# A change to a kernel

A Trainium2 kernel in raw Bass. Each change is traced through the code before it is run; then its result is given, and at the end why.

## The inputs

From the reference program:

~~~python
kernel_name = 'mk_gnn_resnorm_d2_gnn_r8_6564ee'
_drawn_inputs = setup_inputs
def setup_inputs(seed: int=0):
    np.random.seed(seed)
    _w = jnp.asarray
    def _rec_inputs():
        import jax
        import jax.numpy as jnp
        _gk = jax.random.key(seed)
        x = -0.000202 + 1 * jax.random.normal(jax.random.fold_in(_gk, 1), (12500, 256), jnp.float32)
        src = jax.random.randint(jax.random.fold_in(_gk, 2), (200000,), 0, 12500, jnp.int32)
        dst = jax.random.randint(jax.random.fold_in(_gk, 3), (200000,), 0, 12500, jnp.int32)
        _o = jnp.argsort(dst, stable=True)
        src = src[_o]
        dst = dst[_o]
        return (x, src, dst)
    x, src, dst = _rec_inputs()
    def _L0_gnn_setup():
        import jax, jax.numpy as jnp
        import numpy as np
        N_NODES = 3125
        N_EDGES = 50000
        D = 256
        key = jax.random.key(seed)
        k1, k2, k3, k4, k5 = jax.random.split(key, 5)
        feat = jax.random.normal(k1, (N_NODES, D), dtype=jnp.float32)
        src = jax.random.randint(k2, (N_EDGES,), 0, N_NODES, dtype=jnp.int32)
        dst = jax.random.randint(k3, (N_EDGES,), 0, N_NODES, dtype=jnp.int32)
        a = float(np.sqrt(6.0 / (D + D)))
        W1 = jax.random.uniform(k4, (D, D), minval=-a, maxval=a, dtype=jnp.float32)
        W2 = jax.random.uniform(k5, (D, D), minval=-a, maxval=a, dtype=jnp.float32)
        b = jnp.zeros((D,), dtype=jnp.float32)
        return {'feat': feat, 'W1': W1, 'W2': W2, 'b': b, 'src': src, 'dst': dst}
    _L0_gnn_all = _L0_gnn_setup()
    _L0_gnn_in = {k: v for k, v in _L0_gnn_all.items() if k in ('W1', 'W2', 'b')}
    del _L0_gnn_all
    def _L1_gnn_setup():
        import jax, jax.numpy as jnp
        import numpy as np
        N_NODES = 12500
        N_EDGES = 200000
        IN_DIM = 256
        OUT_DIM = 256
        key = jax.random.key(seed)
        k1, k2, k3 = jax.random.split(key, 3)
        x = jax.random.normal(k1, (N_NODES, IN_DIM), dtype=jnp.float32)
        limit = 0.1 * np.sqrt(6.0 / (IN_DIM + OUT_DIM))
        W = jax.random.uniform(k2, (OUT_DIM, IN_DIM), dtype=jnp.float32, minval=-limit, maxval=limit)
        b = jnp.zeros((OUT_DIM,), dtype=jnp.float32)
        edge_index = jax.random.randint(k3, (2, N_EDGES), 0, N_NODES, dtype=jnp.int64)
        return {'x': x, 'W': W, 'b': b, 'edge_index': edge_index}
    _L1_gnn_all = _L1_gnn_setup()
    _L1_gnn_in = {k: v for k, v in _L1_gnn_all.items() if k in ('W', 'b')}
    del _L1_gnn_all
    return {'x': x, 'src': src, 'dst': dst, 'L0_gnn_W1': _L0_gnn_in['W1'], 'L0_gnn_W2': _L0_gnn_in['W2'], 'L0_gnn_b': _L0_gnn_in['b'], 'L1_gnn_W': _L1_gnn_in['W'], 'L1_gnn_b': _L1_gnn_in['b']}
def setup_inputs(seed=0):
    import zlib
    import numpy as np
    out = dict(_drawn_inputs(seed))
    spreads = {'L0_gnn_b': (0.0, 0.8), 'L1_gnn_b': (0.0, 0.1)}
    factors = {'L0_gnn_W2': 3.893}
    for name, (base, spread) in spreads.items():
        noise = np.random.default_rng([zlib.crc32(name.encode()), seed]).standard_normal(out[name].shape)
        drawn = base * np.exp(spread * noise) if base else spread * noise
        out[name] = jnp.asarray(drawn.astype(out[name].dtype))
    for name, factor in factors.items():
        out[name] = (out[name] * factor).astype(out[name].dtype)
    return out
~~~

## The kernel

This version passes the check below. Parts that the changes do not touch are left out, as marked.

~~~python
import concourse.bass as bass
from concourse import mybir
from contextlib import ExitStack
F32, BF16, I32 = mybir.dt.float32, mybir.dt.bfloat16, mybir.dt.int32
ALU = mybir.AluOpType
ACT = mybir.ActivationFunctionType
AX = mybir.AxisListType
P = 128
D = 256
KF = D // P
NODES = 12500
EDGES = 200000
NW = -(-NODES // P)
NPAD = NW * P
LAST_ROWS = NODES - (NW - 1) * P
ROUNDS = NW // 2
U = 32
TILES = ROUNDS * U
GT = 8
GR = U // GT
GROUPS = TILES // GT
DW = D + 1
PITCH = 264
ACC_W = NW + 1
BLOCKS = -(-TILES // P)
FULL_TILES = EDGES // P
LAST_EDGES = EDGES - FULL_TILES * P
LAST_BLOCK_TILES = TILES - (BLOCKS - 1) * P
PAD_SRC = NPAD - 1
PAD_DST = NODES
HB = 16
SB = 7
STEP_BATCHES = 69
STEP_TILES = 480
SRC_BATCHES = (TILES - STEP_TILES) // HB
HI = NW
GPB = P // GT
LAST_K = 1
FIND_K = 0
FIND_U = 8
TURN_U = 24
LAST_TURN_U = 18
LAST_MIX_U = 20
ENDS = ROUNDS - 1
AHEAD = 3
HOTS = 4
SUMS = 4
QT = U // 4
FINAL = -(-EDGES // P) - (ROUNDS - 1) * U
X_CHUNKS = [(w, w + 7) for w in range(0, NW, 7)]
KEPT = 6
KEPT_ROUNDS = ROUNDS - 2
KEPT_TILES = KEPT * KEPT_ROUNDS
UNIT = 3
KEPT_UNITS = KEPT_TILES // UNIT
UNITS = U * PITCH // (UNIT * D)
X_EVERY = 4
BASES_AT = 78
NAT_AT = NW * D - 4 * BLOCKS * P
KE = KEPT * P
DUMP = NPAD
LOOP_FIRST, LOOP_END = 2, ROUNDS - 1
def gnn(nc, x, src, dst, w1, w2, b0, wl, b1, out):
    table = [nc.dram_tensor("scaled_x", (NPAD, D), F32, kind="Internal").ap(),
             nc.dram_tensor("x1", (NPAD, D), F32, kind="Internal").ap()]
    kept = nc.dram_tensor("kept_rows", (KEPT_ROUNDS, P, KEPT * D), F32, kind="Internal").ap()
    base_dram = nc.dram_tensor("group_bases", (BLOCKS * GPB,), I32, kind="Internal").ap()
    sums_dram = [nc.dram_tensor(f"sums{n}", (NPAD + P, DW), F32, kind="Internal").ap() for n in range(2)]
    with ExitStack() as ctx:
        def sb(name, shape, dt=F32):
            return ctx.enter_context(nc.sbuf_tensor(name, shape, dt))
        def sem(name):
            return ctx.enter_context(nc.semaphore(name))
        big = sb("big", [P, ACC_W * DW])
        acc = big[:, :].rearrange("p (w f) -> p w f", w=ACC_W)
        x_all = big[:, 0:NW * D].rearrange("p (w f) -> p w f", w=NW)
        ring = sb("ring", [P, U, PITCH])
# ... lines 78 to 130 left out
        b0_s = sb("b0_s", [P, D])
        b1_s = sb("b1_s", [P, D])
        x_t = [sb(f"x_t{n}", [P, D]) for n in range(2)]
        a_t = [sb(f"a_t{n}", [P, 2, KF, P]) for n in range(2)]
        out_t = [sb(f"out_t{n}", [P, D]) for n in range(2)]
# ... lines 136 to 138 left out
        x_now = [x_t[n][:, :] for n in range(2)]
        x_last = [sums_space[:, n * D:(n + 1) * D] for n in range(2)]
        mask_last = sb("mask_last", [P, 2])
        wl_s = [a_t[n][:, 0, :, :] for n in range(2)]
        e = [sb(f"e{n}", [P, D]) for n in range(2)]
        step_rows = [e[n][:, 0:HI] for n in range(2)]
        scal = sb("scal", [P, 8])
        pair = [scal[:, 2 * n:2 * n + 2] for n in range(4)]
        stats = sb("stats", [P, 2, 6])
        mv = sb("mv", [P, 2, 2])
        banks = ctx.enter_context(nc.psum_tensor("banks", [P, 8, 512], F32))
        def group_sum(buf):
            return banks[:, buf, 0:DW]
        hist = banks[:, 4, 0:HI]
        step_sums = banks[:, 3, 0:HI]
        turned = [banks[:, 4 + s, :] for s in range(2)]
        project = [banks[:, 6, s * D:(s + 1) * D] for s in range(2)]
        project_last = [banks[:, 0, s * D:(s + 1) * D] for s in range(2)]
        found = banks[:, 4:6, 0:UNIT * NW].rearrange("p b (t n) -> p b t n", t=UNIT)
        lane_row = banks[:, 7, 0:P]
        consts_made = sem("consts_made")
        edges_loaded = [sem(f"edges_loaded{n}") for n in range(2)]
        edges_padded = sem("edges_padded")
        weights_loaded = sem("weights_loaded")
# ... lines 163 to 215 left out
        stored = [sem(f"stored{n}") for n in range(2)]
# ... lines 217 to 221 left out
        projected = sem("projected")
        square_ready = sem("square_ready")
# ... lines 224 to 239 left out
        def group_no(layer, i, k):
            return layer * GROUPS + i * GR + k
        def node_no(layer, m):
            return layer * ROUNDS + m
        @block.sync
        def _(sp):
# ... lines 246 to 259 left out
            def load_x_chunk(first, end):
                if end * D > NAT_AT:
                    sp.wait_ge(x_padded, 1)
                whole = min(end, NW - 1)
                sp.dma_start(x_all[:, first:whole, :],
                             x[first * P:whole * P, :].rearrange("(w p) f -> p w f", p=P)).then_inc(x_loaded, 16)
                if end == NW:
                    sp.dma_start(x_all[0:LAST_ROWS, NW - 1, :], x[(NW - 1) * P:NODES, :]).then_inc(x_loaded, 16)
            def load_weights():
                sp.dma_start(w1_s[:, :, :], w1.rearrange("(k p) n -> p k n", p=P)).then_inc(weights_loaded, 16)
                sp.dma_start(w2_s[:, :, :], w2.rearrange("(k p) n -> p k n", p=P)).then_inc(weights_loaded, 16)
                sp.dma_start(wl_s[0].rearrange("p a b -> p (a b)"), wl[0:P, :]).then_inc(weights_loaded, 16)
                sp.dma_start(wl_s[1].rearrange("p a b -> p (a b)"), wl[P:D, :]).then_inc(weights_loaded, 16)
                sp.dma_start(b0_s[:, :], b0.rearrange("(a n) -> a n", a=1).to_broadcast([P, D])).then_inc(weights_loaded, 16)
                sp.dma_start(b1_s[:, :], b1.rearrange("(a n) -> a n", a=1).to_broadcast([P, D])).then_inc(weights_loaded, 16)
            def pass_bases():
                sp.wait_ge(bases_made, 1)
                sp.dma_start(base_dram.rearrange("(b j) -> b j", b=BLOCKS), gmin_i[:, :]).then_inc(bases_stored, 16)
                sp.wait_ge(bases_stored, 16)
                sp.dma_start(base_row[:, :], base_dram.rearrange("(a n) -> a n", a=1)).then_inc(bases_loaded, 16)
            def store_kept(n):
                place, half = n % UNITS, n % (KEPT // UNIT)
                sp.wait_ge(early_in[place], 16 * UNIT * (n // UNITS + 1))
                sp.dma_start(kept[n * UNIT // KEPT, :, half * UNIT * D:(half + 1) * UNIT * D],
                             early[place]).then_inc(kept_out[place], 16)
# ... lines 285 to 292 left out
            def load_x(layer, m, w, s):
                if layer == 1:
                    rows = table[1][bass.ds(w * P, P), :]
                    sp.dma_start(x_t[s][:, :], rows).then_inc(x_in[s], 16)
                elif isinstance(w, int) and w == NW - 1:
                    sp.dma_start(x_t[s][0:LAST_ROWS, :], x[w * P:NODES, :]).then_inc(x_in[s], 16)
                else:
                    sp.dma_start(x_t[s][:, :], x[bass.ds(w * P, P), :]).then_inc(x_in[s], 16)
            def store(layer, m, w, s):
                sp.wait_ge(out_ready[s], node_no(layer, m) + 1)
                if layer == 0:
                    sp.dma_start(table[1][bass.ds(w * P, P), :], out_t[s][:, :]).then_inc(stored[s], 16)
                elif isinstance(w, int) and w == NW - 1:
                    sp.dma_start(out[w * P:NODES, :], out_t[s][0:LAST_ROWS, :]).then_inc(stored[s], 16)
                else:
                    sp.dma_start(out[bass.ds(w * P, P), :], out_t[s][:, :]).then_inc(stored[s], 16)
            def load_x_last(layer):
                first = (NW - 2) * P
                rows = table[1] if layer else x
                for n in range(2):
                    sp.wait_ge(x_in[n], 16 * (node_no(layer, ENDS - 1) + 1))
                sp.dma_start(x_last[0], rows[first:first + P, :]).then_inc(x_in[0], 16)
                sp.dma_start(x_last[1][0:LAST_ROWS, :], rows[first + P:NODES, :]).then_inc(x_in[1], 16)
            def next_pair(layer, m, last=False):
                sp.wait_ge(var_ready, node_no(layer, m) + 1)
                for s in range(0 if last else 2):
                    load_x(layer, m + 1, 2 * m + 2 + s, s)
                for s in range(2):
                    store(layer, m, 2 * m + s, s)
            def layer_end(layer):
                for s in range(2):
                    sp.wait_ge(stored[s], 16 * ((layer + 1) * ROUNDS + 1))
                if layer == 0:
                    sp.sem_inc(table1_whole, 1)
            def sum_rows(layer, s, w):
                sp.dma_start(sums_t[:, s, :], sums_dram[layer][bass.ds(w * P, P), :]).then_inc(sums_in, 16)
            def load_kept(i):
                sp.wait_ge(groups_done, group_no(0, i - 1, 0) + 1)
                sp.dma_start(ring[:, 0:KEPT, 0:D], kept[bass.ds(i - 1, 1), :, :].rearrange(
                    "a p (t f) -> p (a t) f", t=KEPT)).then_inc(kept_in, 16)
            def load_places(i):
                if not (isinstance(i, int) and i == 1):
                    sp.wait_ge(places_made, i - 1)
                sp.dma_start(place_src[:, :], src[bass.ds(i * U * P, KE)].rearrange("(a n) -> a n", a=1)
                             .to_broadcast([P, KE])).then_inc(places_in, 16)
            def middle_round(layer, i, kept_ahead=False, places_ahead=False):
                if kept_ahead:
                    load_kept(i + 1)
                if places_ahead:
                    load_places(i + 2)
                next_pair(layer, i - 1)
            sp.wait_ge(flag_made, 1)
            disordered = sp.value_load(flag[0:1, 0:1], min_val=0, max_val=1)
            with sp.If(disordered == 0):
# ... lines 347 to 349 left out
                for layer in range(2):
# ... lines 351 to 360 left out
                        middle_round(layer, i, layer == 0, layer == 0)
                    middle_round(layer, KEPT_ROUNDS - 1, layer == 0)
                    middle_round(layer, KEPT_ROUNDS)
                    load_x_last(layer)
                    next_pair(layer, ROUNDS - 2, last=True)
                    for s in range(2):
                        store(layer, ROUNDS - 1, NW - 2 + s, s)
                    layer_end(layer)
            with sp.Else():
                sp.wait_ge(acc_zeroed, 1)
                for n in range(2):
                    sp.dma_start(sums_dram[n][0:NPAD, :].rearrange("(p w) f -> p (w f)", p=P),
                                 big[:, 0:NW * DW]).then_inc(sums_zeroed, 16)
# ... lines 374 to 391 left out
        def _(g):
# ... lines 393 to 417 left out
            def gather_quarter(layer, i, q, end=U, first=0):
                g.wait_ge(idx_ready, (layer * ROUNDS + i) * 4 + q + 1)
                g.sem_inc(gather_turn, 1)
                for u in range(max(q * QT, first), min((q + 1) * QT, end)):
                    g.indirect_dma_start(ring[:, u, 0:D], None, table[layer],
                                         bass.IndirectOffsetOnAxis(ap=idx[:, u:u + 1], axis=0)).then_inc(rows_in[u], 16)
            def gather_kept(n):
                place, t = n // UNIT % UNITS, n % UNIT
                if t == 0 and n >= UNITS * UNIT:
                    g.wait_ge(kept_out[place], 16 * (n // (UNITS * UNIT)))
                tile = (n // KEPT + 1) * U + n % KEPT
                sources = first_src[:, n:n + 1] if n < KEPT else src_col[:, tile:tile + 1]
                g.indirect_dma_start(early[place][:, t * D:(t + 1) * D], None, x,
                                     bass.IndirectOffsetOnAxis(ap=sources, axis=0)).then_inc(early_in[place], 16)
            g.wait_ge(first_in, 16)
            for n in range(KEPT):
# ... lines 434 to 475 left out
        def _(act):
# ... lines 477 to 484 left out
            def step_batch(n, half, tiles=SB):
                act.wait_ge(steps_used, n + 1)
                act.sem_inc(act_turn, 1)
                for t in range(tiles):
                    for digit, (first, size) in enumerate(((0, P), (P, HI))):
                        last = nc.scalar.activation(steps[:, half, t, first:first + size], columns[:, 0:size], ACT.Sign,
                                                    bias=step_digits[:, digit, bass.ds(n * SB + t, 1)], scale=-1.0)
                last.then_inc(steps_made, 1)
# ... lines 493 to 510 left out
            act.wait_ge(w_turned, 1)
            nc.scalar.copy(wt_s[:, :, :], banks[:, 0, :].rearrange("p (k o) -> p k o", k=KF)).then_inc(w_copied, 1)
            for c, (first, end) in enumerate(X_CHUNKS):
                if c % 2 == 1:
# ... lines 515 to 518 left out
            def refill(layer, i, q):
                act.wait_ge(groups_done, group_no(layer, i, q) + 1)
                act.sem_inc(act_turn, 1)
                nc.scalar.copy(idx[:, q * QT:(q + 1) * QT],
                               src_col[:, bass.ds(i * U + U + q * QT, QT)]).then_inc(idx_ready, 1)
            def clear_sums(m):
                act.wait_ge(mixed, 2 * m + 2)
                act.sem_inc(act_turn, 1)
                nc.scalar.copy(acc[:, bass.ds(2 * m, 2), :],
                               zeros[:, :].unsqueeze(1).to_broadcast([P, 2, DW])).then_inc(acc_zeroed, 1)
            def take_sums(m, sums):
                act.sem_inc(act_turn, 1)
                nc.scalar.copy(halves[:, :, 0, :], sums[:, :, 0:D]).then_inc(sums_taken, 1)
            def take_turned(layer, m):
                parts = 2 if layer == 0 else 1
                for s in range(2):
                    act.wait_ge(halves_turned, 2 * node_no(layer, m) + s + 1)
                    if s == 0:
                        act.wait_ge(projected, 2 * node_no(layer, m) + 2)
                    act.sem_inc(act_turn, 1)
                    nc.scalar.copy(a_t[s][:, 0:parts, :, :].rearrange("p h k n -> p (h k n)"),
                                   turned[s][:, 0:parts * D]).then_inc(a_ready[s], 1)
            def roots(layer, m):
                if layer == 0:
                    act.wait_ge(square_ready, m + 1)
                    nc.scalar.activation(pair[2], pair[1], ACT.Sqrt).then_inc(norm_ready, 1)
                act.wait_ge(var_ready, node_no(layer, m) + 1)
                nc.scalar.activation(pair[3], mv[:, :, 1], ACT.Sqrt, bias=epsilon[:, 0:1]).then_inc(var_rooted, 1)
            def scale_kept(i):
                act.wait_ge(kept_in, 16 * i)
                act.sem_inc(act_turn, 1)
                act.wait_ge(r_kept_made, i)
                act.sem_inc(act_turn, 1)
                for u in range(KEPT):
                    last = nc.scalar.activation(ring[:, u, 0:D], ring[:, u, 0:D], ACT.Copy,
                                                scale=r_kept[:, bass.ds(i * KEPT + u, 1)])
                last.then_inc(kept_scaled, 1)
            def round_(layer, i, sums, ended, with_kept=False, last=False):
                if with_kept:
                    scale_kept(i)
                for q in range(4):
                    if sums and q == LAST_K + 1:
                        if layer == 0 and not last:
                            clear_sums(i - 1)
                        elif layer == 1:
                            act.wait_ge(groups_added, group_no(layer, i, LAST_K + 1) + SUMS)
                            take_sums(i - 1, acc[:, bass.ds(2 * i - 2, 2), :])
                    if sums and q == (LAST_K + 1 if last else GR - 1):
                        take_turned(layer, i - 1)
                    refill(layer, i, q)
                    if ended and q == 0:
                        roots(layer, i - 2)
            act.wait_ge(flag_made, 1)
            disordered = act.value_load(flag[0:1, 0:1], min_val=0, max_val=1)
            with act.If(disordered == 0):
                for c in range(len(X_CHUNKS)):
                    act.wait_ge(table_stored[c], 16)
                for layer in range(2):
# ... lines 577 to 581 left out
                        round_(layer, i, True, True, layer == 0)
                    round_(layer, ROUNDS - 1, True, True, last=True)
                    if layer == 1:
                        act.wait_ge(groups_added, 2 * GROUPS + SUMS)
                        take_sums(ENDS, acc[:, NW - 2:NW, :])
                    take_turned(layer, ENDS)
                    roots(layer, ENDS - 1)
                    if layer == 0:
                        for m in range(ENDS - 1, ROUNDS):
                            clear_sums(m)
                    roots(layer, ENDS)
            with act.Else():
                for layer in range(2):
                    with act.Fori(0, TILES) as t:
                        act.wait_ge(tile_over, layer * TILES + t + 1)
                        act.sem_inc(act_turn, 1)
                        nc.scalar.copy(idx[:, 0:1], src_col[:, bass.ds(t, 1)]).then_inc(one_idx_ready, 1)
                    with act.Fori(0, ROUNDS) as m:
                        if layer == 1:
                            act.wait_ge(sums_in, 32 * (node_no(layer, m) + 1))
                            take_sums(m, sums_t)
                        take_turned(layer, m)
                        roots(layer, m)
        @block.vector
        def _(v):
            def ordered():
                v.drain()
            def hot_batch(n, batch, half):
                v.wait_ge(hot_used, n + 1)
                for digit, hots, size in ((src_lo, lo_hot, P), (src_hi, hi_hot, HI)):
                    vals = digit[:, bass.ds(batch * HB, HB)]
                    last = nc.vector.tensor_tensor(hots[half], lane_row[:, 0:size].unsqueeze(1).to_broadcast([P, HB, size]),
                                                   vals.unsqueeze(2).to_broadcast([P, HB, size]), ALU.is_equal)
                last.then_inc(hot_made, 1)
# ... lines 616 to 624 left out
            nc.vector.tensor_reduce(bounds[:, 0, :], by_tile, AX.X, ALU.min)
            nc.vector.tensor_reduce(bounds[:, 1, :], by_tile, AX.X, ALU.max).then_inc(bounds_made, 1)
            v.wait_ge(edges_in_cols, 1)
            nc.vector.tensor_scalar(digit_t, src_col[:, 0:TILES], P - 1, None, ALU.bitwise_and)
# ... lines 629 to 660 left out
            nc.vector.tensor_tensor(step_rows[1][:, 0:1], step_sums[:, 0:1], step_rows[0][:, HI - 1:HI],
                                    ALU.add).then_inc(step_diffs_made, 1)
            v.wait_ge(counts_whole, 1)
            nc.vector.tensor_scalar(r[:, :], hist, 1.0, None, ALU.max).then_inc(degree_ready, 1)
            v.wait_ge(degree_rooted, 1)
            nc.vector.reciprocal(r[:, :], root[:, :]).then_inc(r_made, 1)
# ... lines 667 to 688 left out
            v.wait_ge(bad_summed, 1)
            nc.vector.tensor_scalar(flag[:, :], banks[0:1, 2, 0:1], 0.0, None, ALU.is_gt).then_inc(flag_made, 1)
            v.wait_ge(bases_loaded, 16)
            nc.vector.tensor_scalar(block_row[:, :], base_row[:, :], P - 1, None, ALU.bitwise_and)
# ... lines 693 to 708 left out
            def group_hot(first_tile, buf):
                rel = dst_rel[:, bass.ds(first_tile, GT)].unsqueeze(2).to_broadcast([P, GT, P])
                nc.vector.tensor_tensor(dst_hot[:, buf, :, :],
                                        lane_row.unsqueeze(1).to_broadcast([P, GT, P]),
                                        rel, ALU.is_equal).then_inc(dst_hot_made, 1)
            def make_places(i):
                v.wait_ge(places_in, 16 * i)
                nc.vector.tensor_scalar(place_src[:, :], place_src[:, :], P - 1, None, ALU.bitwise_and)
                ordered()
                nc.vector.tensor_scalar(place_hot[:, :], place_src[:, :], lane[:, 0:1], None,
                                        ALU.is_equal).then_inc(places_made, 1)
                shape = [P, 2, UNIT, NW]
                blocks = src_hi[:, bass.ds(i * U, KEPT)].rearrange("p (b t) -> p b t", b=2)
                nc.vector.tensor_tensor(block_hot, lane_row[:, 0:NW].unsqueeze(1).unsqueeze(1).to_broadcast(shape),
                                        blocks.unsqueeze(3).to_broadcast(shape), ALU.is_equal)
                ordered()
            def find_r(i):
                v.wait_ge(places_found, i)
                nc.vector.tensor_tensor(found, found, block_hot, ALU.mult)
                ordered()
                nc.vector.tensor_reduce(r_kept[:, bass.ds(i * KEPT, KEPT)].rearrange("p (b t) -> p b t", b=2), found, AX.X,
                                        ALU.add).then_inc(r_kept_made, 1)
            nc.vector.memset(big[:, NW * D:ACC_W * DW], 0.0)
            for c, (first, end) in enumerate(X_CHUNKS):
# ... lines 733 to 737 left out
            for place in range(UNITS):
                v.wait_ge(kept_out[place], 16 * len(range(place, KEPT_UNITS, UNITS)))
            nc.vector.memset(ring[:, :, D:DW], 1.0).then_inc(ring_ones, 1)
            def load_block(i, k):
                return v.value_load(block_row[0:1, bass.ds(i * GR + k, 1)], min_val=0, max_val=NW - 1)
            def add_group(layer, i, k, block):
                v.wait_ge(groups_done, group_no(layer, i, k) + 1)
                for n in range(2):
                    here = big[:, bass.ds((block + n) * DW, DW)]
                    last = nc.vector.scalar_tensor_tensor(here, group_sum(k % SUMS), here_mask[:, n, bass.ds(i * GR + k, 1)],
                                                          here, ALU.mult, ALU.add)
                last.then_inc(groups_added, 1)
            def mix(m, sums, xs=x_now, mask=pair[0], last=False):
                two = bass.ds(2 * m, 2)
                nc.vector.scalar_tensor_tensor(mask, sums[:, :, D], 0.0, r[:, two], ALU.is_gt, ALU.mult)
                if last:
                    v.wait_ge(halves_turned, 2 * m)
                for s in range(2):
                    v.wait_ge(x_in[s], 16 * (m + 1))
                    nc.vector.scalar_tensor_tensor(halves[:, s, 0, :], xs[s], root[:, bass.ds(2 * m + s, 1)],
                                                   sums[:, s, 0:D], ALU.mult, ALU.add)
                    nc.vector.tensor_tensor(halves[:, s, 1, :], xs[s], sums[:, s, 0:D],
                                            ALU.mult).then_inc(mixed, 1)
                ordered()
            def finish_sums(layer, m, sums, xs=x_now, mask=scal, results=project):
                for s in range(2):
                    v.wait_ge(stored[s], 16 * (node_no(layer, m) + 1))
                if layer == 0:
                    v.wait_ge(projected, 2 * m + 4)
                    for s in range(2):
                        nc.vector.scalar_tensor_tensor(e[s][:, :], results[s], mask[:, s:s + 1], b0_s[:, :],
                                                       ALU.mult, ALU.add)
                    ordered()
                    for s in range(2):
                        nc.vector.scalar_tensor_tensor(e[s][:, :], e[s][:, :], 0.01, e[s][:, :], ALU.mult, ALU.max)
                    ordered()
                    for s in range(2):
                        nc.vector.tensor_tensor_reduce(out=out_t[s][:, :], in0=e[s][:, :], in1=e[s][:, :], scale=1.0,
                                                       scalar=0.0, op0=ALU.mult, op1=ALU.add,
                                                       accum_out=scal[:, 2 + s:3 + s])
                    ordered()
                    v.sem_inc(square_ready, 1)
                else:
                    nc.vector.tensor_scalar(pair[0], sums[:, :, D], 1.0, None, ALU.add)
                    ordered()
                    nc.vector.reciprocal(pair[1], pair[0])
                    ordered()
                    nc.vector.tensor_tensor(pair[2], pair[1], sums[:, :, D], ALU.mult)
                    ordered()
                    for s in range(2):
                        v.wait_ge(x_in[s], 16 * (node_no(1, m) + 1))
                        nc.vector.scalar_tensor_tensor(e[s][:, :], b1_s[:, :], scal[:, 4 + s:5 + s], xs[s],
                                                       ALU.mult, ALU.add)
                    ordered()
                    v.wait_ge(projected, NW + 2 * m + 4)
                    for s in range(2):
                        nc.vector.scalar_tensor_tensor(out_t[s][:, :], results[s], scal[:, 2 + s:3 + s], e[s][:, :],
                                                       ALU.mult, ALU.add)
                    ordered()
            def moments(layer, m, xs=x_now):
                if layer == 0:
                    v.wait_ge(norm_ready, m + 1)
                    nc.vector.tensor_scalar(pair[2], pair[2], 1e-12, None, ALU.max)
                    ordered()
                    nc.vector.reciprocal(pair[0], pair[2])
                    ordered()
                    for s in range(2):
                        nc.vector.scalar_tensor_tensor(out_t[s][:, :], e[s][:, :], scal[:, s:s + 1], xs[s],
                                                       ALU.mult, ALU.add)
                    ordered()
                for s in range(2):
                    nc.vector.bn_stats(stats[:, s, :], out_t[s][:, :])
                ordered()
                for s in range(2):
                    nc.vector.bn_aggr(mv[:, s, :], stats[:, s, :])
                ordered()
                v.sem_inc(var_ready, 1)
            def norm(layer, m):
                v.wait_ge(var_rooted, node_no(layer, m) + 1)
                nc.vector.reciprocal(pair[3], pair[3])
                ordered()
                for s in range(2):
                    nc.vector.tensor_scalar(out_t[s][:, :], out_t[s][:, :], mv[:, s, 0:1], scal[:, 6 + s:7 + s],
                                            ALU.subtract, ALU.mult).then_inc(out_ready[s], 1)
                ordered()
            def round_(layer, i, sums, ended, find=False, last=False):
                block = load_block(i, 0)
                for k in range(GR):
                    first_tile = i * U + (k + AHEAD) * GT
                    if not last or k == 0:
                        group_hot(first_tile, (k + AHEAD) % HOTS)
                    if find and k == FIND_K:
                        make_places(i + 1)
                    if find and k == FIND_K + 1:
                        find_r(i + 1)
                    add_group(layer, i, k, block)
                    if k < GR - 1:
                        block = load_block(i, k + 1)
                    ordered()
                    if ended and k == 0:
                        finish_sums(layer, i - 2, acc[:, bass.ds(2 * i - 4, 2), :])
                        moments(layer, i - 2)
                    if ended and k == LAST_K:
                        norm(layer, i - 2)
                    if sums and k == LAST_K and layer == 0:
                        mix(i - 1, acc[:, bass.ds(2 * i - 2, 2), :])
            v.wait_ge(w_copied, 1)
            v.wait_ge(weights_loaded, 96)
            v.wait_ge(flag_made, 1)
            disordered = v.value_load(flag[0:1, 0:1], min_val=0, max_val=1)
            with v.If(disordered == 0):
                v.wait_ge(acc_zeroed_act, 1)
                ordered()
                for layer in range(2):
                    if layer == 1:
                        v.wait_ge(acc_zeroed, ROUNDS)
                    round_(layer, 0, False, False, layer == 0)
                    round_(layer, 1, True, False, layer == 0)
                    with v.Fori(2, KEPT_ROUNDS) as i:
                        round_(layer, i, True, True, layer == 0)
                    round_(layer, KEPT_ROUNDS, True, True)
                    round_(layer, ROUNDS - 1, True, True, last=True)
                    if layer == 0:
                        mix(ENDS, acc[:, NW - 2:NW, :], x_last, mask_last[:, :], last=True)
                    finish_sums(layer, ENDS - 1, acc[:, NW - 4:NW - 2, :])
                    moments(layer, ENDS - 1)
                    norm(layer, ENDS - 1)
                    finish_sums(layer, ENDS, acc[:, NW - 2:NW, :], x_last, mask_last, project_last)
                    moments(layer, ENDS, x_last)
                    norm(layer, ENDS)
                    if layer == 0:
                        for k in range(1, GR):
                            group_hot(TILES + (k - 1) * GT, (k + AHEAD) % HOTS)
            with v.Else():
                v.wait_ge(acc_zeroed_act, 1)
                ordered()
                v.sem_inc(acc_zeroed, 1)
                for layer in range(2):
                    with v.Fori(0, TILES) as t:
                        n = layer * TILES + t
                        v.wait_ge(tile_over, n + 1)
                        nc.vector.tensor_copy(scal[:, 5:6], dst_col[:, bass.ds(t, 1)]).then_inc(dcol_ready, 1)
                        ordered()
                        v.wait_ge(drow_spread, n + 1)
# ... lines 882 to 898 left out
                    with v.Fori(0, ROUNDS) as m:
                        v.wait_ge(sums_in, 32 * (node_no(layer, m) + 1))
                        if layer == 0:
                            mix(m, sums_t)
# ... lines 903 to 911 left out
            def turn_edges(n):
                pe.wait_ge(edges_float, n + 1)
                for b in range(BLOCKS):
                    rows = P if b < BLOCKS - 1 else LAST_BLOCK_TILES
                    last = nc.tensor.transpose(banks[:, 4 * n + b // 4, (b % 4) * P:(b % 4) * P + rows],
                                               nat[n][0:rows, b * P:(b + 1) * P], ident[0:rows, 0:rows])
                last.then_inc(edges_turned, 1)
            def hist_batch(n, half, first, last_one):
                pe.wait_ge(hot_made, n + 1)
                for t in range(HB):
                    last = nc.tensor.matmul(hist, lo_hot[half][:, t, :], hi_hot[half][:, t, :],
                                            start=first and t == 0, stop=last_one and t == HB - 1)
                last.then_inc(hot_used, 1)
            def step_batch(n, half, first, last_one, tiles=SB):
                pe.wait_ge(steps_made, n + 1)
                for t in range(tiles):
                    last = nc.tensor.matmul(step_sums, steps[:, half, t, 0:P], steps[:, half, t, P:P + HI],
                                            start=first and t == 0, stop=last_one and t == tiles - 1)
                last.then_inc(steps_used, 1)
# ... lines 931 to 938 left out
            def span(n, first):
                for half in range(2):
                    hist_batch(2 * n + half, half, first and half == 0, False)
                    step_batch(2 * n + half, half, first and half == 0, False)
# ... lines 943 to 960 left out
            def turn_halves(layer, m):
                for s in range(2):
                    if layer == 0:
                        pe.wait_ge(mixed, 2 * m + s + 1)
                    elif s == 0:
                        pe.wait_ge(sums_taken, m + 1)
                    for h in range(2 if layer == 0 else 1):
                        for k in range(KF):
                            place = (h * KF + k) * P
                            last = nc.tensor.transpose(turned[s][:, place:place + P], halves[:, s, h, k * P:(k + 1) * P],
                                                       ident[:, :])
                    last.then_inc(halves_turned, 1)
            def products(layer, m, results=project):
                weights = (w1_s, w2_s) if layer == 0 else (wt_s,)
                for s in range(2):
                    pe.wait_ge(a_ready[s], node_no(layer, m) + 1)
                    parts = [(a_t[s][:, h, k, :], w[:, k, :]) for h, w in enumerate(weights) for k in range(KF)]
                    for n, (left, right) in enumerate(parts):
                        last = nc.tensor.matmul(results[s], left, right, start=n == 0, stop=n == len(parts) - 1)
                    last.then_inc(projected, 1)
            def find_places(i):
                pe.wait_ge(places_made, i)
                for t in range(KEPT):
                    last = nc.tensor.matmul(found[:, t // UNIT, t % UNIT, :], place_hot[:, t * P:(t + 1) * P], r[:, :],
                                            start=True, stop=True)
                last.then_inc(places_found, 1)
            def round_(layer, i, finish, end=U, with_kept=False, find=False, last_one=False):
                for k in range(GR):
                    pe.wait_ge(dst_hot_made, group_no(layer, i, k) + 1)
                    pe.wait_ge(groups_added, group_no(layer, i, k) + 1)
                    tiles = range(k * GT, min((k + 1) * GT, end))
                    for u in tiles:
                        if with_kept and u < KEPT:
                            pe.wait_ge(kept_scaled, i)
                        elif u < KEPT:
                            rounds_before = (layer * 2 + i) if layer else (0 if isinstance(i, int) and i == 0 else 1)
                            pe.wait_ge(rows_in[u], 16 * (rounds_before + 1))
                        else:
                            rounds_before = layer * (ROUNDS if u < FINAL else ROUNDS - 1) + i
                            pe.wait_ge(rows_in[u], 16 * (rounds_before + 1))
                        last = nc.tensor.matmul(group_sum(k % SUMS), dst_hot[:, k % HOTS, u - k * GT, :], ring[:, u, 0:DW],
                                                start=u == tiles[0], stop=u == tiles[-1])
                        if u == tiles[-1]:
                            last.then_inc(groups_done, 1)
                        if find and u == FIND_U - 1:
                            find_places(i + 1)
                        if finish and u == (LAST_TURN_U if last_one else TURN_U) - 1:
                            if find:
                                pe.wait_ge(r_kept_made, i + 1)
                            turn_halves(layer, i - 1)
                        if finish and u == (LAST_MIX_U if last_one else U) - 1:
                            products(layer, i - 1)
# ... lines 1013 to 1042 left out
def same(ring):
    return ring[:, 2, 0:P]
_INS = ["x", "src", "dst", "L0_gnn_W1", "L0_gnn_W2", "L0_gnn_b", "L1_gnn_W", "L1_gnn_b"]
def kernel(**inputs):
# ... lines 1047 to 1052 left out
    for name in _INS:
        a = np.ascontiguousarray(inputs[name])
        arrays[f"in_{name}"] = a
        args.append(nc.dram_tensor(f"in_{name}", a.shape, mb.dt.from_np(a.dtype), kind="ExternalInput").ap())
    result = nc.dram_tensor("result", (NODES, D), mb.dt.float32, kind="ExternalOutput").ap()
# ... lines 1058 to 1061 left out
~~~

## The check

Each version is built for the chip and then run in the instruction-level simulator with its race detector on. The run must end, and the outputs must be finite and agree with the reference within bounds. A version can fail by a data race, a semaphore race, a deadlock, NaN or inf, wrong values, a read of memory that it has not written, or a refusal by the build. The simulator fills memory that was never written with NaN and refuses most reads of bytes that still belong to an earlier tile.

## Change 1, to the kernel above

~~~diff
--- before.py
+++ after.py
@@ -142,6 +142,10 @@
         wl_s = [a_t[n][:, 0, :, :] for n in range(2)]
         e = [sb(f"e{n}", [P, D]) for n in range(2)]
         step_rows = [e[n][:, 0:HI] for n in range(2)]
+        e_now = [e[n][:, :] for n in range(2)]
+        out_now = [out_t[n][:, :] for n in range(2)]
+        e_last = [ring[:, FINAL + n, 0:D] for n in range(2)]
+        out_last = [ring[:, FINAL + 2 + n, 0:D] for n in range(2)]
         scal = sb("scal", [P, 8])
         pair = [scal[:, 2 * n:2 * n + 2] for n in range(4)]
         stats = sb("stats", [P, 2, 6])
@@ -153,7 +157,7 @@
         step_sums = banks[:, 3, 0:HI]
         turned = [banks[:, 4 + s, :] for s in range(2)]
         project = [banks[:, 6, s * D:(s + 1) * D] for s in range(2)]
-        project_last = [banks[:, 0, s * D:(s + 1) * D] for s in range(2)]
+        project_last = [banks[:, s, 0:D] for s in range(2)]
         found = banks[:, 4:6, 0:UNIT * NW].rearrange("p b (t n) -> p b t n", t=UNIT)
         lane_row = banks[:, 7, 0:P]
         consts_made = sem("consts_made")
@@ -298,14 +302,14 @@
                     sp.dma_start(x_t[s][0:LAST_ROWS, :], x[w * P:NODES, :]).then_inc(x_in[s], 16)
                 else:
                     sp.dma_start(x_t[s][:, :], x[bass.ds(w * P, P), :]).then_inc(x_in[s], 16)
-            def store(layer, m, w, s):
+            def store(layer, m, w, s, rows=out_now):
                 sp.wait_ge(out_ready[s], node_no(layer, m) + 1)
                 if layer == 0:
-                    sp.dma_start(table[1][bass.ds(w * P, P), :], out_t[s][:, :]).then_inc(stored[s], 16)
+                    sp.dma_start(table[1][bass.ds(w * P, P), :], rows[s]).then_inc(stored[s], 16)
                 elif isinstance(w, int) and w == NW - 1:
-                    sp.dma_start(out[w * P:NODES, :], out_t[s][0:LAST_ROWS, :]).then_inc(stored[s], 16)
+                    sp.dma_start(out[w * P:NODES, :], rows[s][0:LAST_ROWS, :]).then_inc(stored[s], 16)
                 else:
-                    sp.dma_start(out[bass.ds(w * P, P), :], out_t[s][:, :]).then_inc(stored[s], 16)
+                    sp.dma_start(out[bass.ds(w * P, P), :], rows[s]).then_inc(stored[s], 16)
             def load_x_last(layer):
                 first = (NW - 2) * P
                 rows = table[1] if layer else x
@@ -364,7 +368,7 @@
                     load_x_last(layer)
                     next_pair(layer, ROUNDS - 2, last=True)
                     for s in range(2):
-                        store(layer, ROUNDS - 1, NW - 2 + s, s)
+                        store(layer, ROUNDS - 1, NW - 2 + s, s, out_last)
                     layer_end(layer)
             with sp.Else():
                 sp.wait_ge(acc_zeroed, 1)
@@ -565,6 +569,8 @@
                             take_sums(i - 1, acc[:, bass.ds(2 * i - 2, 2), :])
                     if sums and q == (LAST_K + 1 if last else GR - 1):
                         take_turned(layer, i - 1)
+                        if last and layer == 1:
+                            roots(layer, i - 1)
                     refill(layer, i, q)
                     if ended and q == 0:
                         roots(layer, i - 2)
@@ -585,8 +591,8 @@
                         act.wait_ge(groups_added, 2 * GROUPS + SUMS)
                         take_sums(ENDS, acc[:, NW - 2:NW, :])
                     take_turned(layer, ENDS)
-                    roots(layer, ENDS - 1)
                     if layer == 0:
+                        roots(layer, ENDS - 1)
                         for m in range(ENDS - 1, ROUNDS):
                             clear_sums(m)
                     roots(layer, ENDS)
@@ -759,13 +765,26 @@
                     nc.vector.tensor_tensor(halves[:, s, 1, :], xs[s], sums[:, s, 0:D],
                                             ALU.mult).then_inc(mixed, 1)
                 ordered()
-            def finish_sums(layer, m, sums, xs=x_now, mask=scal, results=project):
+            def first_end(m):
                 for s in range(2):
-                    v.wait_ge(stored[s], 16 * (node_no(layer, m) + 1))
+                    v.wait_ge(projected, 2 * m + 3 + s)
+                    nc.vector.scalar_tensor_tensor(e_last[s], project_last[s], mask_last[:, s:s + 1], b0_s[:, :],
+                                                   ALU.mult, ALU.add)
+                    ordered()
+                    nc.vector.scalar_tensor_tensor(e_last[s], e_last[s], 0.01, e_last[s], ALU.mult, ALU.max)
+                    ordered()
+                    nc.vector.tensor_tensor_reduce(out=out_last[s], in0=e_last[s], in1=e_last[s], scale=1.0,
+                                                   scalar=0.0, op0=ALU.mult, op1=ALU.add, accum_out=scal[:, 2 + s:3 + s])
+                ordered()
+                v.sem_inc(square_ready, 1)
+            def finish_sums(layer, m, sums, xs=x_now, results=project, es=e_now, outs=out_now):
+                if outs is out_now:
+                    for s in range(2):
+                        v.wait_ge(stored[s], 16 * (node_no(layer, m) + 1))
                 if layer == 0:
                     v.wait_ge(projected, 2 * m + 4)
                     for s in range(2):
-                        nc.vector.scalar_tensor_tensor(e[s][:, :], results[s], mask[:, s:s + 1], b0_s[:, :],
+                        nc.vector.scalar_tensor_tensor(e[s][:, :], results[s], scal[:, s:s + 1], b0_s[:, :],
                                                        ALU.mult, ALU.add)
                     ordered()
                     for s in range(2):
@@ -786,15 +805,15 @@
                     ordered()
                     for s in range(2):
                         v.wait_ge(x_in[s], 16 * (node_no(1, m) + 1))
-                        nc.vector.scalar_tensor_tensor(e[s][:, :], b1_s[:, :], scal[:, 4 + s:5 + s], xs[s],
+                        nc.vector.scalar_tensor_tensor(es[s], b1_s[:, :], scal[:, 4 + s:5 + s], xs[s],
                                                        ALU.mult, ALU.add)
                     ordered()
                     v.wait_ge(projected, NW + 2 * m + 4)
                     for s in range(2):
-                        nc.vector.scalar_tensor_tensor(out_t[s][:, :], results[s], scal[:, 2 + s:3 + s], e[s][:, :],
+                        nc.vector.scalar_tensor_tensor(outs[s], results[s], scal[:, 2 + s:3 + s], es[s],
                                                        ALU.mult, ALU.add)
                     ordered()
-            def moments(layer, m, xs=x_now):
+            def moments(layer, m, xs=x_now, es=e_now, outs=out_now):
                 if layer == 0:
                     v.wait_ge(norm_ready, m + 1)
                     nc.vector.tensor_scalar(pair[2], pair[2], 1e-12, None, ALU.max)
@@ -802,22 +821,22 @@
                     nc.vector.reciprocal(pair[0], pair[2])
                     ordered()
                     for s in range(2):
-                        nc.vector.scalar_tensor_tensor(out_t[s][:, :], e[s][:, :], scal[:, s:s + 1], xs[s],
+                        nc.vector.scalar_tensor_tensor(outs[s], es[s], scal[:, s:s + 1], xs[s],
                                                        ALU.mult, ALU.add)
                     ordered()
                 for s in range(2):
-                    nc.vector.bn_stats(stats[:, s, :], out_t[s][:, :])
+                    nc.vector.bn_stats(stats[:, s, :], outs[s])
                 ordered()
                 for s in range(2):
                     nc.vector.bn_aggr(mv[:, s, :], stats[:, s, :])
                 ordered()
                 v.sem_inc(var_ready, 1)
-            def norm(layer, m):
+            def norm(layer, m, outs=out_now):
                 v.wait_ge(var_rooted, node_no(layer, m) + 1)
                 nc.vector.reciprocal(pair[3], pair[3])
                 ordered()
                 for s in range(2):
-                    nc.vector.tensor_scalar(out_t[s][:, :], out_t[s][:, :], mv[:, s, 0:1], scal[:, 6 + s:7 + s],
+                    nc.vector.tensor_scalar(outs[s], outs[s], mv[:, s, 0:1], scal[:, 6 + s:7 + s],
                                             ALU.subtract, ALU.mult).then_inc(out_ready[s], 1)
                 ordered()
             def round_(layer, i, sums, ended, find=False, last=False):
@@ -830,6 +849,10 @@
                         make_places(i + 1)
                     if find and k == FIND_K + 1:
                         find_r(i + 1)
+                    if last and layer == 1 and k == LAST_K + 1:
+                        finish_sums(layer, i - 1, acc[:, NW - 4:NW - 2, :])
+                        moments(layer, i - 1)
+                        norm(layer, i - 1)
                     add_group(layer, i, k, block)
                     if k < GR - 1:
                         block = load_block(i, k + 1)
@@ -837,10 +860,12 @@
                     if ended and k == 0:
                         finish_sums(layer, i - 2, acc[:, bass.ds(2 * i - 4, 2), :])
                         moments(layer, i - 2)
-                    if ended and k == LAST_K:
+                    if ended and k == LAST_K and not (last and layer == 0):
                         norm(layer, i - 2)
                     if sums and k == LAST_K and layer == 0:
                         mix(i - 1, acc[:, bass.ds(2 * i - 2, 2), :])
+                    if ended and k == LAST_K and last and layer == 0:
+                        norm(layer, i - 2)
             v.wait_ge(w_copied, 1)
             v.wait_ge(weights_loaded, 96)
             v.wait_ge(flag_made, 1)
@@ -859,12 +884,14 @@
                     round_(layer, ROUNDS - 1, True, True, last=True)
                     if layer == 0:
                         mix(ENDS, acc[:, NW - 2:NW, :], x_last, mask_last[:, :], last=True)
-                    finish_sums(layer, ENDS - 1, acc[:, NW - 4:NW - 2, :])
-                    moments(layer, ENDS - 1)
-                    norm(layer, ENDS - 1)
-                    finish_sums(layer, ENDS, acc[:, NW - 2:NW, :], x_last, mask_last, project_last)
-                    moments(layer, ENDS, x_last)
-                    norm(layer, ENDS)
+                        finish_sums(layer, ENDS - 1, acc[:, NW - 4:NW - 2, :])
+                        moments(layer, ENDS - 1)
+                        norm(layer, ENDS - 1)
+                        first_end(ENDS)
+                    else:
+                        finish_sums(layer, ENDS, acc[:, NW - 2:NW, :], x_last, project_last, e_last, out_last)
+                    moments(layer, ENDS, x_last, e_last, out_last)
+                    norm(layer, ENDS, out_last)
                     if layer == 0:
                         for k in range(1, GR):
                             group_hot(TILES + (k - 1) * GT, (k + AHEAD) % HOTS)
~~~

### Trace

1. Hunks in order.
- Names: `e_last` = ring slots 27, 28 and `out_last` = slots 29, 30, columns 0:256 (FINAL = 1563 - 1536 = 27), plus `e_now` and `out_now`.
- `project_last` moves from the halves of bank 0 to banks 0 and 1.
- SP: `store` takes `rows`; the last pair of each layer is stored from `out_last`.
- ACT: layer 1's `roots(47)` moves into the last round at q = 2, and the copy after the round becomes layer 0 only.
- DVE: `first_end` added; `finish_sums`, `moments` and `norm` take buffers; the `stored` wait is skipped for `out_last`.
- DVE round 48: layer 1 handles pair 47 at k = 2; layer 0 runs `mix(47)` before `norm(46)`.
- DVE tail: rearranged to match.

2. Are slots 27..30 free at a layer's end? PE's formula `layer * (ROUNDS if u < FINAL else ROUNDS - 1) + i` counts only 48 layer 0 gathers into slots from 27 up, so round 48 gathers none there. The gather and PE calls for the last round are left out; both functions have an `end` parameter, and a layer 0 gather into slot 27 in round 48 would contradict the count. Layer 1's call is not proved by this formula. The last writes are round 47's; PE waited on `rows_in[u]` and read them before signalling `groups_done`, and DVE passed every `groups_done` of round 48 before writing. Slot 26 is the last tile that PE reads in round 48 under that end.

3. Does layer 1's first gather overwrite `out_last` while it is being stored? That gather reads `table[1]`. SP's `layer_end` waits for `stored[s]` = 16*(49+1) = 800, which includes the last store, then raises `table1_whole`. Pool's wait is in left-out lines, but gathering x1 needs it. Column 256 holds the ones of `ring[:, :, D:DW]`; the new views stop at 255, so these survive.

4. Banks 0 and 1 are also `group_sum` buffers 0 and 1. Has DVE finished reading bank 1 when PE writes `project_last[1]`? The `products` call itself is left out, but `products` waits for `a_ready[s]`.
- Layer 0: that follows ACT's `take_turned(48)`, `halves_turned`, and `mixed` from `mix(48)`, which runs on DVE after all four `add_group` calls and their drain.
- Layer 1: ACT first waits for `groups_added` at `2 * GROUPS + SUMS`, which means every group is added.
Both banks are free. Bank 0 is next written by layer 1's group 0, which needs gathered x1 rows, so it follows the stores and DVE's reads. Bank 1 comes later still.

5. `first_end(48)` waits for `projected` 99, then 100. Earlier code waits for 2m+4 after both products of pair m, so the semaphore has a credit of 2 and product s of pair m gives 2m+3+s. Value 99 means s = 0 is complete. PE may then be writing bank 1 while DVE reads bank 0. The Trainium skill says that collisions arise within a bank and quadrant; these are different banks. With the former single bank this early wait would have collided, so the bank move matches it.

6. Data inside `first_end`: drains separate the writes of `e_last[s]` from their reads. The reduce for s = 0 writes slot 29 and scal column 2; the next instruction reads bank 1, `mask_last[:, 1:2]` and b0 and writes slot 28, with no dependency. A drain precedes `square_ready`. The mask is written by `mix(48, ..., mask_last, last=True)`. Column 2 was last read by ACT's root for pair 47, and DVE waited for `norm_ready` 48 in `moments(47)`. Pair 48 then reads `e_last` and `x_last` into `out_last`. All operands are SBUF or PSUM with at most one PSUM tensor each.

7. The dropped `stored` wait: can a DMA increment for pair 48 satisfy a wait meant for pair 47? Stores 47 and 48 may now both be in flight on `stored[s]`. Layer 0 waits for 16*48 before `norm(47)` releases store 47, and the next waits are the full total 800, on SP and in layer 1's `finish_sums(0)`. Layer 1 waits for 16*97 = 1552 before store 47, then for 16*99 = 1584. No wait sits at the intermediate count, so the Trainium skill's warning about two DMAs sharing a semaphore is not met. `out_t` is not rewritten before 800.

8. Layer 0, round 48, `mix(47)` ahead of `norm(46)`: does `x_in` = 16*48 depend on that norm? SP's `next_pair(0, 46)` waits for `var_ready` 47, issues both `load_x` calls, and only then waits for `out_ready`. `moments(46)` ran at k = 0, so the load proceeds. `mix` writes `pair[0]` and `halves`; `norm` uses `pair[3]`, `mv` and `out_t`. The mask survives until `finish_sums(47)`. The old `halves` were transposed in round 47 at u = 23, before group 0 of round 48 was signalled done. Round 47 itself keeps the old order, because `last` is false.

9. Layer 1, round 48, k = 2: is there a cycle? DVE has added groups 0 and 1, then waits for `projected` = 98 + 94 + 4 = 196.
- PE produces it after u = 19, in group 2. Its group's hot tile was made in round 47 at k = 3, and its `groups_added` wait needs only group 2 of round 47. It does not need group 2 of this round to be added.
- `turn_halves(47)` at u = 17 needs `sums_taken` 48. ACT's `take_sums(47)` needs `group_no(1,48,2) + 4`: exactly groups through k = 1, already added.
- ACT's `take_turned(47)` needs `projected` 194, the products of pair 46. PE can then compute 195 and 196.
- ACT's new `roots(47)` waits for `var_ready` 97, supplied by DVE's `moments(47)`; DVE's norm waits for `var_rooted` 97, supplied by ACT. PE needs nothing more from ACT for its products.
- ACT's `refill` for q = 2 follows; the gathers of round 48 used indices refilled in round 47.
No cycle.

10. Values and reuse there: `acc[:, 94:96]` is pair 47. The early read of column D uses the same completion point as `take_sums(47)`, groups 0 and 1 of round 48. `x_in` 16*97 comes from `next_pair(46)`, and SP waits for that value before loading `x_last`. `stored` 1552 is store 46, released by `norm(46)` at k = 1. Bank 6 was last read by `finish_sums(46)` at k = 0, before the `groups_added` that freed ACT's copy. `mv` and `pair[3]` were consumed at k = 1.

11. Counts of `roots` in layer 1: 46 at q = 0, 47 at q = 2, 48 at the tail; DVE signals in the same order. Layer 0 keeps 46, 47, 48. Positional arguments of the final `finish_sums` match `xs, results, es, outs`. The fallback calls are partly left out; the defaults preserve their buffers.

12. No fault followed from the printed code. The riskiest new access is DVE's use of ring slots 27..30 against gathers; it is closed by the 48-gather count for slots from FINAL up and by `layer_end` before `table1_whole`. The remaining doubt is the left-out calls. The forecast is a pass.

Verdict before the run: it passes the check (chance of passing: 87 in 100).

### Result

The version passed the check.

## Why change 1 passed

A near version failed with a data race:

~~~text
PsumBankConflict: PSUM bank conflict (core 0): DVE READ(banks) and the earlier PE WRITE(banks) both use PSUM bank 0, partitions 0-31, and nothing orders them: the earlier instruction is PE instruction #4232 and engine DVE is only synchronized with PE instructions through #4228.
Prior Instruction I-6275 :  PE Matmult out=[dt.float32@banks_set+256:[[4096, 128], [1, 256]]] in=[dt.float32@w2_s_set+256:[[512, 128], [1, 256]], dt.float32@a_t1_set+384:[[512, 128], [1, 128]]] start_tensor_calc=False stop_tensor_calc=True tile_size=(128, 128) tile_position=(0, 0)  update:S[projected]++1
[cut]
~~~

From that version to this one:

~~~diff
--- before.py
+++ after.py
@@ -158,5 +158,5 @@
         turned = [banks[:, 4 + s, :] for s in range(2)]
         project = [banks[:, 6, s * D:(s + 1) * D] for s in range(2)]
-        project_last = [banks[:, 0, s * D:(s + 1) * D] for s in range(2)]
+        project_last = [banks[:, s, 0:D] for s in range(2)]
         found = banks[:, 4:6, 0:UNIT * NW].rearrange("p b (t n) -> p b t n", t=UNIT)
         lane_row = banks[:, 7, 0:P]
~~~

The place most easily broken is the early read in `first_end`. It waits with `v.wait_ge(projected, 2 * m + 3 + s)`; for m = 48 that is 99 and then 100. The value 99 shows only that the s = 0 product is complete, so the four s = 1 matmuls may still be writing while DVE reads the first result.

`project_last = [banks[:, s, 0:D] for s in range(2)]` keeps this right: DVE reads bank 0 while PE writes bank 1, and the second read waits for 100.

The near version had both results in bank 0. Its message names the pair: the matmul into `banks_set+256`, from `w2_s_set` and `a_t1_set` with `stop_tensor_calc=True`, is the last of the s = 1 product. DVE is synchronized only through #4228, while that matmul is #4232, so exactly four matmuls are unordered. Columns 256 and up are disjoint from those DVE reads, yet the bank is the same.

The deciding rule is the Trainium skill's PSUM page: two engines must not access one bank and quadrant at once, even at disjoint columns. The message agrees. The old kernel used the same single bank safely, because `finish_sums` waited for `2 * m + 4`, both products, before reading either. The chip was not run.

The trace in hindsight. The forecast was right. Step 5 decided it: it set 99 against the s = 1 matmuls still running and predicted the collision for "the former single bank", which the near run shows. Step 4 rested partly on the left-out `products` call. Step 2 rested on left-out gather and PE calls, and admitted that layer 1's last gathers were "not proved"; step 12 still leaned on that count for both layers. The pass settles this in the simulator for the path that ran: no gather raced with ring slots 27 to 30. It likewise supports step 9's finding of no cycle in layer 1's last round.

To carry over. When a wait for two PSUM results is split so that one is read as soon as it is complete, check that the other, still being written by TensorE, lies in a different bank; disjoint columns of one bank on the same partitions still collide.
